# A change to a kernel

A Trainium2 kernel in raw Bass. Each change is traced through the code before it is run; then its result is given, and at the end why.

## The inputs

From the reference program:

~~~python
kernel_name = 'mk_flamingo_gated_d1_seqx_r4_3ad631'
~~~

The reference program's inputs, by name, type and shape:

~~~text
x: float32 [8, 512, 256]
ctx_1024: float32 [8, 1024, 256]
g_xattn: float32 [1]
g_ffn: float32 [1]
L0_xattn_Wq1: float32 [256, 256]
L0_xattn_Wk1: float32 [256, 256]
L0_xattn_Wv1: float32 [256, 256]
L0_xattn_Wq2: float32 [256, 256]
L0_xattn_Wk2: float32 [256, 256]
L0_xattn_Wv2: float32 [256, 256]
L0_xattn_fc1_w: float32 [256, 256]
L0_xattn_fc1_b: float32 [256]
L0_xattn_fc2_w: float32 [256, 256]
L0_xattn_fc2_b: float32 [256]
L0_xattn_ln1_g: float32 [256]
L0_xattn_ln1_b: float32 [256]
L0_xattn_ln2_g: float32 [256]
L0_xattn_ln2_b: float32 [256]
L0_xattn_ln3_g: float32 [256]
L0_xattn_ln3_b: float32 [256]
L0_ffn_Wr: float32 [256, 8]
L0_ffn_W1: float32 [8, 256, 1024]
L0_ffn_b1: float32 [8, 1024]
L0_ffn_W2: float32 [8, 1024, 256]
L0_ffn_b2: float32 [8, 256]
~~~

## The kernel

This version passes the check below. Parts that the changes do not touch are left out, as marked.

~~~python
from contextlib import ExitStack
import concourse.bass as bass
from concourse import mybir
F32 = mybir.dt.float32
F16 = mybir.dt.float16
I32 = mybir.dt.int32
U32 = mybir.dt.uint32
ALU = mybir.AluOpType
ACT = mybir.ActivationFunctionType
AX = mybir.AxisListType
P = 128
EPS = 1e-5
MASKED = -3.0e38
# ... lines 14 to 27 stand in the diff
EMPTIED = {
# ... lines 29 to 56 stand in the diff
    def __init__(self, j, offset):
        self.j, self.offset = j, offset
    def times(self, n, plus):
        at = n * self.offset + plus
        return at if self.j is None else self.j * n + at
def flamingo_moe_kernel(nc, x, ctx_in, g_x, g_f, wq1, wk1, wv1, wq2, wk2, wv2, fc1_w, fc1_b, fc2_w, fc2_b,
                        ln1_g, ln1_b, ln2_g, ln2_b, ln3_g, ln3_b, wr, w1, b1, w2, b2, out, xs):
    B, S, D = x.shape
    SK = ctx_in.shape[1]
    E, _, F = w1.shape
    DC, QT, KT = D // P, S // P, SK // P
    FC = F // P
    T = B * S
    CAP = int(T * 1.25 / E)
    SLOTS = 2 * CAP
    ROW = xs.shape[1]
# ... lines 73 to 79 stand in the diff
    with ctx:
        def sb(name, shape, dt=F32):
            return ctx.enter_context(nc.sbuf_tensor(name, shape, dt))
# ... lines 83 to 91 left out
        W_IN = 32
        def load_expert(eng, e):
            eng.dma_start(w1_raw, w1[e].rearrange("(c p) f -> p c f", p=P)).then_inc(w_in, 16)
            eng.dma_start(w2_raw, w2[e].rearrange("(c p) d -> p c d", p=P)).then_inc(w_in, 16)
        attention(nc, locals())
        experts(nc, locals())
def mm3(pe, out, left, right, first=True, last=True):
    (lh, ll), (rh, rl) = left, right
    pe.matmul(out, lh, rh, start=first, stop=False)
    pe.matmul(out, lh, rl, start=False, stop=False)
    return pe.matmul(out, ll, rh, start=False, stop=last)
def attention(nc, g):
# ... lines 104 to 107 left out
    B, S, D, SK, E, F, DC, QT, KT, FC, T, CAP, SLOTS, ROW, TOKEN, WEIGHT, SCALE, SELF_W = (g[n] for n in (
# ... lines 109 to 111 left out
    with ExitStack() as ctx:
        def sb(name, shape, dt=F32):
            return ctx.enter_context(nc.sbuf_tensor(name, shape, dt))
# ... lines 115 to 123 left out
        key2 = sb("key2", [P, SK])
        iota_e = sb("iota_e", [P, E])
# ... lines 126 to 131 stand in the diff
        wr_sb = sb("wr_sb", [P, DC, E])
        a1 = pair("a1", [P, DC, D])
        a2 = pair("a2", [P, DC, D])
        wv1_p, wv2_p = pair("wv1", [P, DC, D]), pair("wv2", [P, DC, D])
        fc1_p, fc2_p = pair("fc1", [P, DC, D]), pair("fc2", [P, DC, D])
        b1_raw = sb("b1_raw", [E * FC + DC, P])
        gates_in = sb("gates_in", [P, 2])
        x_sb = sb("x_sb", [P, QT, D])
        xn = sb("xn", [P, QT, D])
# ... lines 141 to 147 left out
        y1 = sb("y1", [P, QT, D])
        x2 = sb("x2", [P, QT, D])
        x2T = pair("x2T", [P, DC, S])
        c_sb = sb("c_sb", [P, KT, D])
        c_p = pair("c", [P, KT, D])
# ... lines 153 to 156 left out
        p2T = pair("p2T", [P, KT, S])
        c2T = pair("c2T", [P, DC, S])
        x3 = sb("x3", [P, QT, D])
        xr = sb("xr", [P, QT, D])
        x3b = sb("x3b", [P, QT, D])
        x3T = pair("x3T", [P, DC, S])
        fh = sb("fh", [P, DC, S])
        fh_p = pair("fh", [P, DC, S])
        x4 = sb("x4", [P, QT, D])
        x4T = sb("x4T", [P, DC, S])
        rows = sb("rows", [P, QT, ROW])
# ... lines 168 to 173 stand in the diff
        top = [sb(f"top{n}", [P, QT]) for n in range(2)]
        ntop = [sb(f"ntop{n}", [P, QT]) for n in range(2)]
# ... lines 176 to 194 left out
        newly = sb("newly", [P, 2 * E])
        raw_w = {n: sm2[:, i // 2, (i % 2) * DC * D:(i % 2 + 1) * DC * D].rearrange("p (c d) -> p c d", c=DC)
                 for i, n in enumerate(("wq1", "wk1", "wq2", "wk2", "wv1", "wv2", "fc1", "fc2"))}
        wT = {n: t[:, :, 0:D] for n, t in (("wq1", fh), ("wk1", x4T))}
        wT["wq2"], wT["wk2"] = fh[:, :, D:2 * D], x4T[:, :, D:2 * D]
        blank = x3[:, 0:2, :].rearrange("p t d -> p (t d)")[:, 0:ROW]
        pool_t = [psum(f"bank_t{n}", [P, 512]) for n in range(2)]
        pool_m = [psum(f"bank_m{n}", [P, 512]) for n in range(2)]
        pool_s = [psum(f"bank_s{n}", [P, 1024]) for n in range(2)]
        banks = {"T": pool_t, "M": pool_m, "S": pool_s}
        ev = {n: sem(n) for n in SIGNALS}
        setup_in, vec_in, const_p, const_v = sem("setup_in"), sem("vec_in"), sem("const_p"), sem("const_v")
        wT_p, wT_v, a_p, a_v, gates = sem("wT_p"), sem("wT_v"), sem("a_p"), sem("a_v"), sem("gates")
        blank_out, settled = sem("blank_out"), sem("settled")
# ... lines 209 to 211 left out
        def done(name, ins):
            ins.then_inc(ev[name], unit(name))
        def need(eng, name, it, k=None):
            n, k = SIGNALS[name], SIGNALS[name] - 1 if k is None else k
            eng.wait_ge(ev[name], it.times(n * unit(name), 1 + (k + 1) * unit(name)))
        def before(eng, name, it):
            eng.wait_ge(ev[name], it.times(SIGNALS[name] * unit(name), 1))
        def live(i, step):
            return 0 <= i - LAG[step[0]] < B
        def fills_in(pool, i):
            return [(s, k) for s in ORDER if live(i, s) for k in range(FILLS[pool].get(s, 0))]
        def fill(pool, step, k, i):
            index = fills_in(pool, i).index((step, k))
            assert len(fills_in(pool, i)) % 2 == 0
            return index
        def bank_of(pool, step, k, at):
            return banks[pool][fill(pool, step, k, at[0]) % 2]
        def open_fill(pe, pool, step, k, at):
            i, j = at
# ... lines 231 to 241 stand in the diff
            else:
                number = numbers[was[1]]
            need(pe, event, Iteration(j, i - back - LAG[was[0][0]]), number)
            return banks[pool][index % 2]
        def walk(eng, body):
            def one(i, j):
# ... lines 248 to 258 stand in the diff
                if n != "dispatched":
                    eng.sem_inc(ev[n], 1)
        def settle(eng):
            eng.sem_inc(settled, 1)
# ... lines 263 to 271 left out
        def _(sp):
# ... lines 273 to 277 left out
            sp.dma_start(b1_raw[0:E * FC, :], b1.rearrange("e (c p) -> (e c) p", p=P)).then_inc(vec_in, 16)
            sp.dma_start(b1_raw[E * FC:, :], fc1_b.rearrange("(c p) -> c p", p=P)).then_inc(vec_in, 16)
            sp.dma_start(wr_sb[:], wr.rearrange("(c p) e -> p c e", p=P)).then_inc(vec_in, 16)
            for v, n in ((ln1_g, "g1"), (ln1_b, "o1"), (ln2_g, "g2"), (ln2_b, "o2"), (ln3_g, "g3"), (ln3_b, "o3"),
                         (fc2_b, "fc2_b")):
                sp.dma_start(vec[n][:], v.partition_broadcast(P)).then_inc(vec_in, 16)
# ... lines 284 to 290 stand in the diff
                    before(sp, "ctx_l", it)
                    before(sp, "ctxT_p", it)
                    done("ctx_in", sp.dma_start(c_sb[:], batch(ctx_in, it)))
# ... lines 294 to 300 stand in the diff
            sp.wait_ge(ev["x4_out"], 1 + 16 * B)
            g["load_expert"](sp, 0)
        @block.gpsimd
        def _(pool):
            credit(pool, names[4:20])
            pool.memset(ident[:], 0.0).then_inc(const_p, 1)
            pool.memset(tri[:], 1.0).then_inc(const_p, 1)
            pool.memset(ones[:], 1.0).then_inc(const_p, 1)
# ... lines 309 to 314 stand in the diff
                pool.iota(key1[:, q_seg[t]:q_seg[t] + P * (t + 1)], [[1, P * (t + 1)]], base=0, channel_multiplier=0,
                          allow_small_or_imprecise_dtypes=True).then_inc(const_p, 1)
            pool.iota(key2[:], [[1, SK]], base=0, channel_multiplier=0,
                      allow_small_or_imprecise_dtypes=True).then_inc(const_p, 1)
            pool.iota(iota_e[:], [[1, E]], base=0, channel_multiplier=0,
                      allow_small_or_imprecise_dtypes=True).then_inc(const_p, 1)
            pool.iota(slot_off[:], [[0, QT], [CAP, 2]], base=-1, channel_multiplier=0,
# ... lines 322 to 328 stand in the diff
                               pattern=[[1, P]], channel_multiplier=-1).then_inc(const_p, 1)
            for t in range(QT):
                d = key1[:, q_seg[t] + P * t:q_seg[t] + P * (t + 1)]
# ... lines 332 to 338 stand in the diff
            pool.wait_ge(gates, 1)
# ... lines 340 to 352 stand in the diff
                of = vec[offset][:].unsqueeze(1).to_broadcast([P, QT, D])
                done(scaled, pool.tensor_tensor(src[:], src[:], sc, ALU.mult))
                need(pool, scaled, it)
                done(ready, pool.tensor_tensor(dst[:], src[:], of, ALU.add))
            def step(s, it, at):
                if s == "b_ctx":
# ... lines 359 to 361 left out
                    done("ctx_l", pool.tensor_tensor(c_p[1][:], c_sb[:], c_p[0][:], ALU.subtract))
                if s == "c_x3T":
                    need(pool, "x3", it)
# ... lines 365 to 372 stand in the diff
                if s == "c_fc1":
                    for c in range(DC):
                        need(pool, "fh_h", it, c)
                        if c == 0:
# ... lines 377 to 394 stand in the diff
                    for t in range(QT):
                        for k in range(2):
                            n = 2 * t + k
# ... lines 398 to 411 stand in the diff
                    pe.wait_ge(wT_v, i - 1)
                for eb in range(DC):
# ... lines 414 to 418 left out
            nb = E * FC + DC
            pe.transpose(pool_m[0][:, 0:nb], b1_raw[:], ident[0:nb, 0:nb]).then_inc(wT_p, 1)
# ... lines 421 to 430 left out
            def part(p, *i):
                return p[0][i], p[1][i]
            def turn(src, c, tiles, pool, step, k, at):
                bank = open_fill(pe, pool, step, k, at)
                for n, t in enumerate(tiles):
                    m = pe.transpose(bank[:, n * P:(n + 1) * P], src[:, t, c * P:(c + 1) * P], ident[:])
                return m
# ... lines 438 to 465 left out
            def step(s, it, at):
# ... lines 467 to 516 left out
                if s == "b_p2T":
                    need(pe, "p2", it)
                    for k in range(KT):
                        bank = open_fill(pe, "T", s, k, at)
                        for t in range(QT):
                            m = pe.transpose(bank[:, t * P:(t + 1) * P], sm2[:, t, k * P:(k + 1) * P], ident[:])
                        done("p2T_p", m)
                if s == "c_x4T":
# ... lines 525 to 540 stand in the diff
                    for t in range(QT):
                        for d in range(DC):
                            m = pe.matmul(bank[:, t * E:(t + 1) * E], x4T[:, d, t * P:(t + 1) * P], wr_sb[:, d, :],
                                          start=d == 0, stop=d == DC - 1)
                    done("logits_p", m)
                if s == "a_p1T":
                    need(pe, "p1", it)
                    for k in range(QT):
                        bank = open_fill(pe, "T", s, k, at)
# ... lines 550 to 587 left out
        EVACUATE = {
            "b_ctx": ("T", "ctxT_p", ctxT, "ctxT_h", "ctxT_l", "s2_p"),
            "c_x3T": ("T", "x3T_p", x3T, "x3T_h", "x3T_l", "fc1_p"),
            "b_q2T": ("M", "q2T_p", q2T, "q2T_h", "q2T_l", "s2_p"),
# ... lines 592 to 619 stand in the diff
                        done(high, act.activation(dst, bank_of(pool, s, k, at)[:, 0:w], ACT.Copy))
                if s == "b_ctx":
# ... lines 622 to 628 stand in the diff
                if s == "c_fc1":
                    for c in range(DC):
                        need(act, "fc1_p", it, c)
# ... lines 632 to 637 stand in the diff
                    for t in (b0, b0 + 1):
                        done("p2", act.activation(sm2[:, t, :], sm2[:, t, :], ACT.Exp, bias=ntop[1][:, t:t + 1],
                                                  scale=SCALE, accum_out=total[1][:, t:t + 1]))
                if s == "a_s1":
                    need(act, "nmax1", it)
                    for t in range(QT):
                        o, w = q_seg[t], P * (t + 1)
                        done("p1", act.activation(sm1[:, o:o + w], sm1[:, o:o + w], ACT.Exp,
                                                  bias=ntop[0][:, t:t + 1], scale=SCALE,
# ... lines 647 to 657 left out
        def _(dve):
# ... lines 659 to 663 left out
            dve.tensor_copy(b1T[:], pool_m[0][:, 0:E * FC + DC]).then_inc(wT_v, 1)
            for n, p in (("wv1", wv1_p), ("wv2", wv2_p), ("fc1", fc1_p), ("fc2", fc2_p)):
                ins = dve.tensor_copy(p[0][:], raw_w[n])
            ins.then_inc(const_v, 1)
            dve.wait_ge(const_v, 1)
            for n, p in (("wv1", wv1_p), ("wv2", wv2_p), ("fc1", fc1_p), ("fc2", fc2_p)):
                ins = dve.tensor_tensor(p[1][:], raw_w[n], p[0][:], ALU.subtract)
            ins.then_inc(const_v, 1)
            for i, p in enumerate((a1, a2)):
                dve.wait_ge(a_p, i + 1)
                src = pool_s[i][:, 0:DC * D].rearrange("p (c d) -> p c d", c=DC)
# ... lines 675 to 681 stand in the diff
                need(dve, f"bn{n}", it)
                settle(dve)
# ... lines 684 to 695 stand in the diff
                need(dve, e, it)
                ins = dve.tensor_scalar(nz_k[n][:], bank_of("M", s, 0, at)[:, 0:tiles], 0.0, None, ALU.not_equal)
                done(nz, ins)
                need(dve, lp, it)
                ins = dve.tensor_reduce(length[n][:], bank_of("M", s, 1, at)[:, 0:tiles], AX.X, ALU.add)
# ... lines 701 to 711 left out
                need(dve, name, it, 2)
            def step(s, it, at):
# ... lines 714 to 734 stand in the diff
                    count(0, QT, s, at, it, SELF_W, key1, mask1)
                if s in ("b_s2a", "b_s2b"):
                    b0 = 0 if s == "b_s2a" else 2
# ... lines 738 to 744 left out
                        ins = dve.tensor_tensor_reduce(sm2[:, t, :], bank_of("S", s, n, at)[:], mask2[:], 1.0,
                                                       -3.4e38, ALU.add, ALU.max, top[1][:, t:t + 1])
# ... lines 747 to 764 left out
                if s == "c_fc2":
                    need(dve, "x3b", it)
                    before(dve, "x4_out", it)
                    for h in range(2):
                        need(dve, "fc2_p", it, h)
# ... lines 770 to 792 stand in the diff
                        o = (t % 2) * D
# ... lines 794 to 807 stand in the diff
                    need(dve, "route", it, r[0])
                    r[0] += 1
                if s == "c_logits":
                    need(dve, "logits_p", it)
                    ins = dve.tensor_copy(lg[:], bank_of("M", s, 0, at)[:, 0:QT * E].rearrange(
# ... lines 813 to 858 left out
def experts(nc, g):
    (w1, w2, b2, out, xs, ident, b1T, w_in, w1_raw, w2_raw) = (g[n] for n in (
        "w1", "w2", "b2", "out", "xs", "ident", "b1T", "w_in", "w1_raw", "w2_raw"))
    D, E, F, DC, FC, T, SLOTS, ROW, TOKEN, WEIGHT, CAP, W_IN = (g[n] for n in (
        "D", "E", "F", "DC", "FC", "T", "SLOTS", "ROW", "TOKEN", "WEIGHT", "CAP", "W_IN"))
    CH = 2 * P
    NCH = SLOTS // CH
    PAIR = 2 * NCH
    HF = FC // 2
    assert SLOTS % CH == 0 and E % 2 == 0
    with ExitStack() as ctx:
        def sb(name, shape, dt=F32):
            return ctx.enter_context(nc.sbuf_tensor(name, shape, dt))
# ... lines 872 to 879 left out
        xT_p = [[sb(f"sxT_{n}{h}", [P, DC, CH], F16) for h in "hl"] for n in range(2)]
# ... lines 881 to 885 left out
        bias = [sb(f"bias{n}", [P, FC]) for n in range(2)]
        zero1 = sb("zero1", [P, 1], I32)
        bank_x = [psum(f"bank_x{n}", [P, DC, CH]) for n in range(2)]
        bank_h = [psum(f"bank_h{n}", [P, 2, CH]) for n in range(4)]
        bank_y = [psum(f"bank_y{n}", [P, 2, D]) for n in range(2)]
        N = {"w_h": 4, "w_l": 4, "b2_in0": 1, "b2_in1": 1, "slot_in0": NCH, "slot_in1": NCH, "xT_f": PAIR, "xT_h": PAIR, "xT_l": PAIR,
# ... lines 892 to 894 left out
        ev = {n: sem("e_" + n) for n in N}
# ... lines 896 to 898 left out
        def done(n, ins):
            ins.then_inc(ev[n], unit(n))
        CREDIT = 64
        def upto(eng, n, j, k):
            eng.wait_ge(ev[n], j * (N[n] * unit(n)) + (CREDIT + k * unit(n)))
        def credit(eng, names):
            for n in names:
                if n != "added":
                    eng.sem_inc(ev[n], CREDIT)
# ... lines 908 to 913 left out
            def two_experts(j, last):
                for h in range(2):
                    upto(sp, "y_b", j, 2 * NCH * (h - 1))
                    done(f"b2_in{h}", sp.dma_start(b2_bc[h][:], b2[j * 2 + h].partition_broadcast(P)))
                    for c in range(NCH):
                        n = h * NCH + c
                        upto(sp, "y_w", j, 2 * n - 2)
                        upto(sp, "dest", j, 2 * n - 2)
                        done(f"slot_in{n % 2}", sp.dma_start(slot_x[n % 2][:], xs_v[j * PAIR + n]))
                        if c == 1 and not (last and h == 1):
                            upto(sp, "w_l", j, 2 * h + 2)
                            g["load_expert"](sp, j * 2 + (h + 1))
# ... lines 926 to 929 left out
        def _(pool):
# ... lines 931 to 939 left out
            def two_experts(j, last):
                for n in range(PAIR):
                    for t in range(2):
                        k = 2 * n + t
                        upto(pool, f"slot_in{n % 2}", j, n // 2 + 1)
                        upto(pool, "y_w", j, k + 1)
                        done("dest", pool.tensor_tensor(
                            dest[t][:], slot_x[n % 2][:, t, TOKEN:TOKEN + 1].bitcast(I32), zero1[:], ALU.add))
                        upto(pool, "dest", j, k + 1)
                        pool.sem_inc(zeroed, 1)
                        done("added", pool.indirect_dma_start(
                            out, bass.IndirectOffsetOnAxis(ap=dest[t][:].bitcast(U32), axis=0), ys[t][:], None,
                            compute_op=ALU.add, oob_is_err=True))
                        if n % NCH == 2 and t == 0 and not (last and n > NCH):
                            split_low(j, n // NCH + 1)
                        pool.wait_ge(ev["added"], j * (16 * 2 * PAIR) + 16 * (k + 1))
                        pool.sem_inc(ev["ys_free"], 1)
# ... lines 957 to 961 left out
        def _(pe):
            credit(pe, names[8:12])
            def turn(j, n):
                upto(pe, f"slot_in{n % 2}", j, n // 2 + 1)
                upto(pe, "xT_l", j, n - 1)
                for d in range(DC):
                    for t in range(2):
# ... lines 969 to 978 stand in the diff
                    for b in range(HF):
                        k = n * HF + b
                        upto(pe, "hid_l", j, k - 3)
                        bank = bank_h[k % 4]
                        for f2 in range(2):
                            f = 2 * b + f2
                            for d in range(DC):
                                fs = slice(f * P, (f + 1) * P)
# ... lines 987 to 992 stand in the diff
                            if t == 0 and f % 2 == 0:
                                upto(pe, "hid_l", j, n * HF + f // 2 + 1)
                            ts = slice(t * P, (t + 1) * P)
                            m = mm3(pe, bank_y[n % 2][:, t, :],
# ... lines 997 to 1002 stand in the diff
            def split_high(j, h):
                act.wait_ge(w_in, j * (2 * W_IN) + W_IN * (h + 1))
                upto(act, "y_f", j, NCH * (h - 1))
                done("w_h", act.activation(w1_p[h % 2][0][:], w1_raw, ACT.Copy))
                done("w_h", act.activation(w2_p[h % 2][0][:], w2_raw, ACT.Copy))
                done("bias", act.activation(bias[h % 2][:], b1T[:, bass.ds((j * 2 + h) * FC, FC)], ACT.Copy))
            def two_experts(j, last):
                for n in range(PAIR):
# ... lines 1011 to 1019 stand in the diff
                        upto(act, "hid_l", j, k - 1)
                        for f2 in range(2):
                            f = 2 * b + f2
# ... lines 1023 to 1043 stand in the diff
                        if b == 0:
                            upto(dve, "y_f", j, n - 1)
                        fs = slice(2 * b, 2 * b + 2)
                        done("hid_h", dve.tensor_copy(hid_p[n % 2][0][:, fs, :], hid[b % 2][:]))
# ... lines 1048 to 1053 stand in the diff
                    for t in range(2):
                        k = 2 * n + t
                        done("y_b", dve.tensor_tensor(yb[t][:], bank_y[n % 2][:, t, :], b2_bc[h][:], ALU.add))
                        upto(dve, "y_b", j, k + 1)
                        upto(dve, "ys_free", j, k - 1)
                        choice = (n % NCH * 2 + t) // (CAP // P)
# ... lines 1060 to 1065 stand in the diff
        'L0_ffn_Wr', 'L0_ffn_W1', 'L0_ffn_b1', 'L0_ffn_W2', 'L0_ffn_b2']
def kernel(**inputs):
# ... lines 1068 to 1081 left out
    xs = nc.dram_tensor("slot_rows", (slots, d + 4), _mybir.dt.float32, kind="Internal").ap()
# ... lines 1083 to 1085 left out
~~~

## The check

Each version is built for the chip and then run in the instruction-level simulator with its race detector on. The run must end, and the outputs must be finite and agree with the reference within bounds. A version can fail by a data race, a semaphore race, a deadlock, NaN or inf, wrong values, a read of memory that it has not written, or a refusal by the build. The simulator fills memory that was never written with NaN and refuses most reads of bytes that still belong to an earlier tile. The race detector takes semaphore waits and drains, with what follows from them, as order. Queue order serves between TensorE's matmuls and transposes, except in the row-tile case below; on another engine it does not order a compute instruction's write after an earlier compute instruction's read, whatever the distance. It also counts as data races, when nothing orders them, two engines on one PSUM bank and 32-partition quadrant, reads included; two matmuls from different row tiles of one tiling mode into one bank and quadrant; and two Pool instructions in which different Q7 cores both read or both write the same 16 partitions, the cores being counted from each operand's start partition. A wait on an engine's compute instruction covers its earlier compute instructions. Most reads of SBUF or PSUM bytes last written under another tensor's name are refused, padding included.

## Change 1, to the kernel above

~~~diff
--- before.py
+++ after.py
@@ -14,14 +14,15 @@
 NEVER = 1.0e9
 SKIP = 30000.0
 ORDER = [
-    "b_ctx", "c_x3T", "b_q2T", "a_ln0", "c_fc1", "b_len", "a_xnT", "b_s2a", "c_fc2", "b_s2b", "c_ln3",
-    "a_q1T", "a_len", "a_s1", "b_p2T", "c_x4T", "b_c2T", "c_logits", "a_p1T", "c_rank", "a_c1T", "b_z2",
-    "b_ln2", "a_z1", "c_slots", "a_ln1", "a_x2T", "c_gone",
+    "b_q2T", "b_ctx", "a_xnT", "b_len", "a_q1T", "b_s2a", "d_send", "c_x3T", "a_len", "b_s2b", "c_fc1",
+    "a_s1", "c_fc2", "a_p1T", "c_n3", "a_c1T", "b_p2T", "c_x4", "a_z1", "c_n4", "a_n1", "b_c2T0", "b_c2T1",
+    "c_x4T", "b_z2", "a_x2T", "z_ln0", "c_logits", "b_n2", "z_n0", "c_rank", "c_slots",
 ]
-LAG = {"a": 0, "b": 1, "c": 2}
+LAG = {"z": 0, "a": 1, "b": 2, "c": 3, "d": 4}
+DEPTH = max(LAG.values())
 FILLS = {
     "T": {"b_ctx": 4, "c_x3T": 2, "a_xnT": 2, "b_p2T": 8, "c_x4T": 2, "a_p1T": 4, "a_x2T": 2},
-    "M": {"b_q2T": 2, "c_fc1": 2, "b_len": 2, "c_fc2": 2, "a_q1T": 2, "a_len": 2, "b_c2T": 2,
+    "M": {"b_q2T": 2, "c_fc1": 2, "b_len": 2, "c_fc2": 2, "a_q1T": 2, "a_len": 2, "b_c2T0": 1, "b_c2T1": 1,
           "c_logits": 1, "a_c1T": 2, "c_rank": 1, "b_z2": 2, "a_z1": 2},
     "S": {"b_s2a": 2, "b_s2b": 2, "a_s1": 2},
 }
@@ -29,28 +30,29 @@
     "b_ctx": ("ctxT_l", range(4)), "c_x3T": ("x3T_l", range(2)), "a_xnT": ("xnT_l", range(2)),
     "b_p2T": ("p2T_l", range(8)), "c_x4T": ("x4T", range(2)), "a_p1T": ("p1T_l", range(4)),
     "a_x2T": ("x2T_l", range(2)), "b_q2T": ("q2T_l", range(2)), "c_fc1": ("fh", range(2)),
-    "c_fc2": ("y3", range(2)), "a_q1T": ("q1T_l", range(2)), "b_c2T": ("c2T_l", range(2)),
+    "c_fc2": ("y3", range(2)), "a_q1T": ("q1T_l", range(2)), "b_c2T0": ("c2T_l", [0]),
+    "b_c2T1": ("c2T_l", [1]),
     "c_logits": ("logits", [0]), "a_c1T": ("c1T_l", range(2)), "c_rank": ("route", [6]),
     "b_z2": ("y2", [1, 3]), "a_z1": ("y1", [1, 3]), "b_s2a": ("sm2", [0, 1]), "b_s2b": ("sm2", [2, 3]),
     "a_s1": ("sm1", [2, 3]), "b_len": (("nz2", "len2"), None), "a_len": (("nz1", "len1"), None),
 }
 SIGNALS = {
     "x_in": 1, "ctx_in": 1, "xr_in": 1, "x4_out": 1, "dispatched": 8,
-    "bn0": 4, "mv0": 1, "ve0": 1, "rstd0": 1, "xn": 1, "xn_h": 1, "xn_l": 1,
+    "bn0": 4, "mv0": 1, "ve0": 1, "rstd0": 1, "nm0": 1, "nb0": 1, "xn": 1, "xn_h": 1, "xn_l": 1,
     "xnT_p": 2, "xnT_h": 2, "xnT_l": 2, "q1T_p": 2, "q1T_h": 2, "q1T_l": 2,
     "e1_p": 1, "nz1": 1, "len1_p": 1, "len1": 1, "mask1": 1, "inv1": 3,
     "s1_p": 2, "sm1": 4, "nmax1": 1, "p1": 4, "p1T_p": 4, "p1T_h": 4, "p1T_l": 4,
     "c1T_p": 2, "c1T_h": 2, "c1T_l": 2, "z1_p": 2, "y1": 4,
-    "bn1": 4, "mv1": 1, "ve1": 1, "rstd1": 1, "yn1": 1, "yg1": 1, "x2": 1,
+    "bn1": 4, "mv1": 1, "ve1": 1, "rstd1": 1, "nm1": 1, "nb1": 1, "yn1": 1, "yg1": 1, "x2": 1,
     "x2T_p": 2, "x2T_h": 2, "x2T_l": 2,
     "ctx_h": 1, "ctx_l": 1, "ctxT_p": 4, "ctxT_h": 4, "ctxT_l": 4,
     "q2T_p": 2, "q2T_h": 2, "q2T_l": 2, "e2_p": 1, "nz2": 1, "len2_p": 1, "len2": 1, "mask2": 1,
     "inv2": 3, "s2_p": 4, "sm2": 4, "nmax2": 2, "p2": 4, "p2T_p": 8, "p2T_h": 8, "p2T_l": 8,
     "c2T_p": 2, "c2T_h": 2, "c2T_l": 2, "z2_p": 2, "y2": 4,
-    "bn2": 4, "mv2": 1, "ve2": 1, "rstd2": 1, "yn2": 1, "yg2": 1, "x3": 1,
+    "bn2": 4, "mv2": 1, "ve2": 1, "rstd2": 1, "nm2": 1, "nb2": 1, "yn2": 1, "yg2": 1, "x3": 1,
     "x3b": 1, "x3T_p": 2, "x3T_h": 2, "x3T_l": 2, "fc1_p": 2, "fh": 2, "fh_h": 2, "fh_l": 2,
-    "fc2_p": 2, "y3": 2, "bn3": 4, "mv3": 1, "ve3": 1, "rstd3": 1, "yn3": 1, "yg3": 1, "yb3": 1, "x4": 1,
-    "bn4": 4, "mv4": 1, "ve4": 1, "rstd4": 1, "rowx": 1, "x4T_p": 2, "x4T": 2,
+    "fc2_p": 2, "y3": 2, "bn3": 4, "mv3": 1, "ve3": 1, "rstd3": 1, "nm3": 1, "nb3": 1, "yn3": 1, "yg3": 1, "xro": 1, "x4": 1,
+    "bn4": 4, "mv4": 1, "ve4": 1, "rstd4": 1, "nm4": 1, "nb4": 1, "rowx": 1, "x4T_p": 2, "x4T": 2,
     "logits_p": 1, "logits": 1, "route": 12, "gap": 1, "gate": 1, "rank_p": 1, "slots": 1, "rows_gone": 1,
 }
 class Iteration:
@@ -73,7 +75,7 @@
     TOKEN, WEIGHT = D, D + 1
     SCALE = 1.0 / 4.0
     SELF_W = P * QT * (QT + 1) // 2
-    assert D == 256 and S == 512 and SK == 1024 and E == 8 and CAP % P == 0 and B > 2
+    assert D == 256 and S == 512 and SK == 1024 and E == 8 and CAP % P == 0 and B > DEPTH
     q_seg = [P * t * (t + 1) // 2 for t in range(QT)]
     k_seg = [P * (t * QT - t * (t - 1) // 2) for t in range(QT)]
     ctx = ExitStack()
@@ -126,6 +128,7 @@
         slot_off = sb("slot_off", [P, QT, 2])
         neg_half = sb("neg_half", [P, QT])
         eps = sb("eps", [P, QT])
+        neg_one = sb("neg_one", [P, QT])
         token = sb("token", [P, QT])
         taken = sb("taken", [P, 2 * E], F16)
         vec = {n: sb(n + "_bc", [P, D]) for n in ("g1", "o1", "g2", "o2", "g3", "o3", "fc2_b")}
@@ -168,6 +171,8 @@
         stat = [sb(f"stat{n}", [P, QT, 6]) for n in range(5)]
         mv = [sb(f"mv{n}", [P, QT, 2]) for n in range(5)]
         ve = [sb(f"ve{n}", [P, QT]) for n in range(5)]
+        nm = [sb(f"nm{n}", [P, QT]) for n in range(5)]
+        nb = [sb(f"nb{n}", [P, QT]) for n in range(5)]
         rstd = [sb(f"rstd{n}", [P, QT]) for n in range(5)]
         nz_k = [sb("nz_k1", [P, QT], F16), sb("nz_k2", [P, KT], F16)]
         length = [sb(f"length{n}", [P, 1]) for n in range(2)]
@@ -231,11 +236,12 @@
             index = fill(pool, step, k, i)
             if index >= 2:
                 was, back = fills_in(pool, i)[index - 2], 0
-            elif i > 0:
-                was, back = fills_in(pool, i - 1)[index - 2], 1
-                assert j is None or was == fills_in(pool, i)[index - 2]
             else:
-                return banks[pool][index % 2]
+                back = next((n for n in range(1, i + 1) if fills_in(pool, i - n)), None)
+                if back is None:
+                    return banks[pool][index % 2]
+                was = fills_in(pool, i - back)[index - 2]
+                assert j is None or (back == 1 and was == fills_in(pool, i)[index - 2])
             event, numbers = EMPTIED[was[0]]
             if was[0] == "b_len" or was[0] == "a_len":
                 event, number = event[was[1]], 0
@@ -248,11 +254,11 @@
                 for s in ORDER:
                     if live(i, s):
                         body(s, Iteration(j, i - LAG[s[0]]), (i, j))
-            for i in (0, 1):
+            for i in range(DEPTH):
                 one(i, None)
-            with eng.Fori(0, B - 2) as j:
-                one(2, j)
-            for i in (B, B + 1):
+            with eng.Fori(0, B - DEPTH) as j:
+                one(DEPTH, j)
+            for i in range(B, B + DEPTH):
                 one(i, None)
         def credit(eng, names):
             for n in names:
@@ -284,7 +290,7 @@
             sp.dma_start(gates_in[:, 0:1], g_x.partition_broadcast(P)).then_inc(vec_in, 16)
             sp.dma_start(gates_in[:, 1:2], g_f.partition_broadcast(P)).then_inc(vec_in, 16)
             def step(s, it, at):
-                if s == "a_ln0":
+                if s == "z_ln0":
                     before(sp, "xn", it)
                     done("x_in", sp.dma_start(x_sb[:], batch(x, it)))
                 if s == "b_ctx":
@@ -294,7 +300,7 @@
                 if s == "c_x3T":
                     before(sp, "x4", it)
                     done("xr_in", sp.dma_start(xr[:], batch(x, it)))
-                if s == "c_ln3":
+                if s == "c_x4":
                     need(sp, "x4", it)
                     done("x4_out", sp.dma_start(out_rows(it), x4[:]))
             walk(sp, step)
@@ -309,6 +315,7 @@
             pool.memset(blank, 0.0).then_inc(const_p, 1)
             pool.memset(neg_half[:], -0.5).then_inc(const_p, 1)
             pool.memset(eps[:], EPS).then_inc(const_p, 1)
+            pool.memset(neg_one[:], -1.0).then_inc(const_p, 1)
             pool.memset(taken[:], 0.0).then_inc(const_p, 1)
             pool.memset(rows[:], 0.0).then_inc(const_p, 1)
             for t in range(QT):
@@ -322,7 +329,7 @@
                       allow_small_or_imprecise_dtypes=True).then_inc(const_p, 1)
             pool.iota(token[:], [[P, QT]], base=0, channel_multiplier=1,
                       allow_small_or_imprecise_dtypes=True).then_inc(const_p, 1)
-            pool.wait_ge(const_p, 12 + QT)
+            pool.wait_ge(const_p, 13 + QT)
             pool.affine_select(out=ident[:], in_=ident[:], compare_op=ALU.not_equal, fill=1.0, base=0,
                                pattern=[[-1, P]], channel_multiplier=1).then_inc(const_p, 1)
             pool.affine_select(out=tri[:], in_=tri[:], compare_op=ALU.is_ge, fill=0.0, base=0,
@@ -332,7 +339,7 @@
                 pool.affine_select(out=d, in_=d, compare_op=ALU.is_ge, fill=NEVER, base=0, pattern=[[-1, P]],
                                    channel_multiplier=1).then_inc(const_p, 1)
             pool.iota(blank[:, TOKEN:TOKEN + 1].bitcast(I32), [[0, 1]], base=T, channel_multiplier=1).then_inc(const_p, 1)
-            pool.wait_ge(const_p, 15 + 2 * QT)
+            pool.wait_ge(const_p, 16 + 2 * QT)
             pool.dma_start(xs.rearrange("(c p) d -> p c d", p=P),
                            blank.unsqueeze(1).to_broadcast([P, E * SLOTS // P, ROW])).then_inc(blank_out, 16)
             pool.dma_start(out[T:T + P, :], blank[:, 0:D]).then_inc(blank_out, 16)
@@ -340,13 +347,16 @@
             pool.wait_ge(vec_in, 16 * 12)
             for n in ("g3", "o3"):
                 pool.tensor_scalar(vec[n][:], vec[n][:], tanh_g[:, 0:1], None, ALU.mult).then_inc(const_p, 1)
-            pool.wait_ge(const_p, 17 + 2 * QT)
-            pool.wait_ge(blank_out, 32)
+            pool.wait_ge(const_p, 18 + 2 * QT)
             def norm_rstd(n, it):
                 need(pool, f"mv{n}", it)
                 done(f"ve{n}", pool.tensor_tensor(ve[n][:], mv[n][:, :, 1], eps[:], ALU.add))
+                done(f"nm{n}", pool.tensor_tensor(nm[n][:], mv[n][:, :, 0], neg_one[:], ALU.mult))
                 need(pool, f"ve{n}", it)
                 done(f"rstd{n}", pool.tensor_tensor(rstd[n][:], ve[n][:], neg_half[:], ALU.pow))
+                need(pool, f"nm{n}", it)
+                need(pool, f"rstd{n}", it)
+                done(f"nb{n}", pool.tensor_tensor(nb[n][:], nm[n][:], rstd[n][:], ALU.mult))
             def affine(n, it, src, dst, scale, offset, scaled, ready):
                 need(pool, f"yn{n}", it)
                 sc = vec[scale][:].unsqueeze(1).to_broadcast([P, QT, D])
@@ -365,8 +375,9 @@
                     before(pool, "y3", it)
                     fb = vec["fc2_b"][:].unsqueeze(1).to_broadcast([P, QT, D])
                     done("x3b", pool.tensor_tensor(x3b[:], x3[:], fb, ALU.add))
-                if s == "a_ln0":
+                if s == "z_ln0":
                     norm_rstd(0, it)
+                if s == "z_n0":
                     need(pool, "xn_h", it)
                     before(pool, "c1T_p", it)
                     done("xn_l", pool.tensor_tensor(xn_p[1][:], xn[:], xn_p[0][:], ALU.subtract))
@@ -377,18 +388,28 @@
                             before(pool, "fc2_p", it)
                         done("fh_l", pool.tensor_tensor(fh_p[1][:, c, :], fh[:, c, :], fh_p[0][:, c, :],
                                                         ALU.subtract))
-                if s == "c_ln3":
+                    need(pool, "xr_in", it)
+                    before(pool, "x4", it)
+                    ob = vec["o3"][:].unsqueeze(1).to_broadcast([P, QT, D])
+                    done("xro", pool.tensor_tensor(xr[:], xr[:], ob, ALU.add))
+                if s == "c_fc2":
                     norm_rstd(3, it)
-                    affine(3, it, x4, x4, "g3", "o3", "yg3", "yb3")
+                if s == "c_n3":
+                    need(pool, "yn3", it)
+                    sc = vec["g3"][:].unsqueeze(1).to_broadcast([P, QT, D])
+                    done("yg3", pool.tensor_tensor(x4[:], x4[:], sc, ALU.mult))
+                if s == "c_x4":
                     norm_rstd(4, it)
-                if s == "b_ln2":
+                if s == "a_z1":
+                    norm_rstd(1, it)
+                if s == "a_n1":
+                    before(pool, "y2", it)
+                    affine(1, it, y1, x2, "g1", "o1", "yg1", "x2")
+                if s == "b_z2":
                     norm_rstd(2, it)
+                if s == "b_n2":
                     affine(2, it, x3, x3, "g2", "o2", "yg2", "x3")
-                if s == "a_ln1":
-                    norm_rstd(1, it)
-                    before(pool, "y2", Iteration(it.j, it.offset))
-                    affine(1, it, y1, x2, "g1", "o1", "yg1", "x2")
-                if s == "c_slots":
+                if s == "d_send":
                     need(pool, "slots", it)
                     need(pool, "rowx", it)
                     settle(pool)
@@ -398,14 +419,19 @@
                             done("dispatched", pool.indirect_dma_start(
                                 xs, bass.IndirectOffsetOnAxis(ap=slot[:, n:n + 1].bitcast(U32), axis=0),
                                 rows[:, t, :], None, bounds_check=E * SLOTS - 1, oob_is_err=False))
-                if s == "c_gone":
-                    pool.wait_ge(ev["dispatched"], it.times(16 * 2 * QT, 16 * 2 * QT))
+                if s == "c_n4":
+                    SENT = 16 * 2 * QT
+                    if it.j is not None or it.offset > 0:
+                        pool.wait_ge(ev["dispatched"], it.times(SENT, 0))
+                    else:
+                        pool.wait_ge(blank_out, 32)
                     pool.sem_inc(ev["rows_gone"], 1)
             walk(pool, step)
+            pool.wait_ge(ev["dispatched"], 16 * 2 * QT * B)
         @block.tensor
         def _(pe):
             credit(pe, names[20:40])
-            pe.wait_ge(const_p, 13 + QT)
+            pe.wait_ge(const_p, 14 + QT)
             pe.wait_ge(setup_in, 16 * 8)
             for i, n in enumerate(("wq1", "wk1", "wq2", "wk2")):
                 if i >= 2:
@@ -525,16 +551,16 @@
                     need(pe, "rowx", it)
                     for c in range(DC):
                         done("x4T_p", turn(rows, c, range(QT), "T", s, c, at))
-                if s == "b_c2T":
+                if s in ("b_c2T0", "b_c2T1"):
+                    c = int(s[-1])
                     need(pe, "ctx_l", it)
-                    for c in range(DC):
-                        bank = open_fill(pe, "M", s, c, at)
-                        for k in range(KT):
-                            if c == 0:
-                                need(pe, "p2T_l", it, k)
-                            m = mm3(pe, bank[:], part(c_p, slice(None), k, slice(c * P, (c + 1) * P)),
-                                    part(p2T, slice(None), k, slice(None)), k == 0, k == KT - 1)
-                        done("c2T_p", m)
+                    bank = open_fill(pe, "M", s, 0, at)
+                    for k in range(KT):
+                        if c == 0:
+                            need(pe, "p2T_l", it, k)
+                        m = mm3(pe, bank[:], part(c_p, slice(None), k, slice(c * P, (c + 1) * P)),
+                                part(p2T, slice(None), k, slice(None)), k == 0, k == KT - 1)
+                    done("c2T_p", m)
                 if s == "c_logits":
                     need(pe, "x4T", it)
                     bank = open_fill(pe, "M", s, 0, at)
@@ -592,28 +618,33 @@
             "a_xnT": ("T", "xnT_p", xnT, "xnT_h", "xnT_l", "s1_p"),
             "a_q1T": ("M", "q1T_p", q1T, "q1T_h", "q1T_l", "s1_p"),
             "b_p2T": ("T", "p2T_p", p2T, "p2T_h", "p2T_l", "c2T_p"),
-            "b_c2T": ("M", "c2T_p", c2T, "c2T_h", "c2T_l", "z2_p"),
+            "b_c2T0": ("M", "c2T_p", c2T, "c2T_h", "c2T_l", "z2_p"),
+            "b_c2T1": ("M", "c2T_p", c2T, "c2T_h", "c2T_l", "z2_p"),
             "a_p1T": ("T", "p1T_p", p1T, "p1T_h", "p1T_l", "c1T_p"),
             "a_c1T": ("M", "c1T_p", c1T, "c1T_h", "c1T_l", "z1_p"),
             "a_x2T": ("T", "x2T_p", x2T, "x2T_h", "x2T_l", "q2T_p"),
         }
+        def number(s, k):
+            return 1 if s == "b_c2T1" else k
         def where(s, k, t):
             if s == "b_ctx":
                 return t[:, k // 2, (k % 2) * 512:(k % 2 + 1) * 512], 512
             if s == "a_p1T":
                 w = P * (QT - k)
                 return t[:, k_seg[k]:k_seg[k] + w], w
-            return t[:, k, :], 512
+            return t[:, number(s, k), :], 512
         @block.scalar
         def _(act):
             credit(act, names[40:70])
             act.wait_ge(vec_in, 16 * 12)
             act.activation(tanh_g[:], gates_in[:], ACT.Tanh).then_inc(gates, 1)
+            NORMS = {"z_n0": (0, x_sb, xn, "xn"), "a_n1": (1, y1, y1, "yn1"), "b_n2": (2, x3, x3, "yn2"),
+                     "c_n3": (3, x4, x4, "yn3"), "c_n4": (4, x4, rows, "rowx")}
             def step(s, it, at):
                 if s in EVACUATE:
                     pool, filled, t, high, _, reader = EVACUATE[s]
                     for k in range(FILLS[pool][s]):
-                        need(act, filled, it, k)
+                        need(act, filled, it, number(s, k))
                         if k == 0:
                             before(act, reader, it)
                         dst, w = where(s, k, t[0])
@@ -622,7 +653,20 @@
                     need(act, "ctx_in", it)
                     before(act, "c2T_p", it)
                     done("ctx_h", act.activation(c_p[0][:], c_sb[:], ACT.Copy))
-                if s == "a_xnT":
+                for ln, (n, src, dst, ready) in NORMS.items():
+                    if s == ln:
+                        need(act, f"nb{n}", it)
+                        if n == 0:
+                            before(act, "y1", it)
+                            before(act, "xn_l", it)
+                            before(act, "xnT_p", it)
+                        if n == 4:
+                            need(act, "rows_gone", it)
+                        for t in range(QT):
+                            m = act.activation(dst[:, t, 0:D], src[:, t, :], ACT.Identity, bias=nb[n][:, t:t + 1],
+                                               scale=rstd[n][:, t:t + 1])
+                        done(ready, m)
+                if s == "z_n0":
                     need(act, "xn", it)
                     before(act, "c1T_p", it)
                     done("xn_h", act.activation(xn_p[0][:], xn[:], ACT.Copy))
@@ -632,6 +676,9 @@
                         before(act, "fh_l", it)
                         done("fh", act.activation(fh[:, c, :], bank_of("M", s, c, at)[:], ACT.Relu,
                                                   bias=b1T[:, E * FC + c:E * FC + c + 1]))
+                        need(act, "fh", it, c)
+                        before(act, "fc2_p", it)
+                        done("fh_h", act.activation(fh_p[0][:, c, :], fh[:, c, :], ACT.Copy))
                 if s in ("b_s2a", "b_s2b"):
                     b0 = 0 if s == "b_s2a" else 2
                     need(act, "nmax2", it, b0 // 2)
@@ -675,7 +722,7 @@
                 dve.tensor_copy(p[0][:], src).then_inc(const_v, 1)
                 dve.wait_ge(const_v, 3 + i)
                 dve.tensor_tensor(p[1][:], src, p[0][:], ALU.subtract).then_inc(a_v, 1)
-            dve.wait_ge(const_p, 17 + 2 * QT)
+            dve.wait_ge(const_p, 18 + 2 * QT)
             def norm_stats(n, it, src, width):
                 for t in range(QT):
                     done(f"bn{n}", dve.bn_stats(stat[n][:, t, :], src[:, t, 0:width]))
@@ -684,12 +731,6 @@
                 for t in range(QT):
                     ins = dve.bn_aggr(mv[n][:, t, :], stat[n][:, t, :])
                 done(f"mv{n}", ins)
-            def normalise(n, it, src, dst, ready):
-                need(dve, f"rstd{n}", it)
-                for t in range(QT):
-                    ins = dve.tensor_scalar(dst[:, t, 0:D], src[:, t, :], mv[n][:, t, 0:1], rstd[n][:, t:t + 1],
-                                            ALU.subtract, ALU.mult)
-                done(ready, ins)
             def count(n, tiles, s, at, it, width, key, mask):
                 e, nz, lp, ln, mk = ("e1_p", "nz1", "len1_p", "len1", "mask1") if n == 0 else \
                     ("e2_p", "nz2", "len2_p", "len2", "mask2")
@@ -714,21 +755,14 @@
                 if s in EVACUATE:
                     pool, _, t, high, low, _ = EVACUATE[s]
                     for k in range(FILLS[pool][s]):
-                        need(dve, high, it, k)
+                        need(dve, high, it, number(s, k))
                         dst, w = where(s, k, t[1])
                         hi, _ = where(s, k, t[0])
                         ins = dve.tensor_tensor(dst, bank_of(pool, s, k, at)[:, 0:w], hi, ALU.subtract)
                         done(low, ins)
-                if s == "a_ln0":
+                if s == "z_ln0":
                     need(dve, "x_in", it)
                     norm_stats(0, it, x_sb, D)
-                    before(dve, "y1", it)
-                    before(dve, "xn_l", it)
-                    normalise(0, it, x_sb, xn, "xn")
-                if s == "c_fc1":
-                    for c in range(DC):
-                        need(dve, "fh", it, c)
-                        done("fh_h", dve.tensor_copy(fh_p[0][:, c, :], fh[:, c, :]))
                 if s == "b_len":
                     count(1, KT, s, at, it, SK, key2, mask2)
                 if s == "a_len":
@@ -770,23 +804,20 @@
                         src = bank_of("M", s, h, at)[:].rearrange("p (t d) -> p t d", t=2)
                         ins = dve.tensor_tensor(x4[:, 2 * h:2 * h + 2, :], src, x3b[:, 2 * h:2 * h + 2, :], ALU.add)
                         done("y3", ins)
-                if s == "c_ln3":
                     need(dve, "y3", it)
                     norm_stats(3, it, x4, D)
-                    normalise(3, it, x4, x4, "yn3")
-                    need(dve, "yb3", it)
-                    need(dve, "xr_in", it)
+                if s == "c_x4":
+                    need(dve, "yg3", it)
+                    need(dve, "xro", it)
                     done("x4", dve.tensor_tensor(x4[:], x4[:], xr[:], ALU.add))
                     need(dve, "x4", it)
                     norm_stats(4, it, x4, D)
-                    before(dve, "rows_gone", it)
-                    normalise(4, it, x4, rows, "rowx")
                 if s in ("b_z2", "a_z1"):
                     n, z, y, res, dst = (1, "z2_p", "y2", x2, x3) if s == "b_z2" else (0, "z1_p", "y1", xn, y1)
                     invert(n, it, "p2" if n else "p1")
                     if n:
-                        before(dve, "x3T_p", Iteration(it.j, it.offset))
-                        before(dve, "x3b", Iteration(it.j, it.offset))
+                        before(dve, "x3T_p", it)
+                        before(dve, "x3b", it)
                     for t in range(QT):
                         if t % 2 == 0:
                             need(dve, z, it, t // 2)
@@ -794,14 +825,8 @@
                         ins = dve.scalar_tensor_tensor(dst[:, t, :], bank_of("M", s, t // 2, at)[:, o:o + D],
                                                        inv[n][:, t:t + 1], res[:, t, :], ALU.mult, ALU.add)
                         done(y, ins)
-                if s == "b_ln2":
-                    need(dve, "y2", it)
-                    norm_stats(2, it, x3, D)
-                    normalise(2, it, x3, x3, "yn2")
-                if s == "a_ln1":
-                    need(dve, "y1", it)
-                    norm_stats(1, it, y1, D)
-                    normalise(1, it, y1, y1, "yn1")
+                    need(dve, y, it)
+                    norm_stats(2 if n else 1, it, dst, D)
                 r = [0]
                 def link(ins):
                     done("route", ins)
@@ -969,10 +994,9 @@
                         m = pe.transpose(bank_x[n % 2][:, d, t * P:(t + 1) * P],
                                          slot_x[n % 2][:, t, d * P:(d + 1) * P], ident[:])
                 done("xT_f", m)
-            with pe.Fori(0, E // 2) as j:
+            def two_experts(j, last):
                 for n in range(PAIR):
                     h = n // NCH
-                    turn(j, n)
                     if n % NCH == 0:
                         upto(pe, "w_l", j, 2 * h + 2)
                     upto(pe, "xT_l", j, n + 1)
@@ -987,6 +1011,8 @@
                                 m = mm3(pe, bank[:, f2, :], (w1_p[h][0][:, d, fs], w1_p[h][1][:, d, fs]),
                                         (xT_p[n % 2][0][:, d, :], xT_p[n % 2][1][:, d, :]), d == 0, d == DC - 1)
                         done("h_f", m)
+                    if not (last and n == PAIR - 1):
+                        turn(j, n + 1)
                     upto(pe, "y_b", j, 2 * n - 2)
                     for t in range(2):
                         for f in range(FC):
@@ -997,6 +1023,10 @@
                                     (hid_p[n % 2][0][:, f, ts], hid_p[n % 2][1][:, f, ts]),
                                     (w2_p[h][0][:, f, :], w2_p[h][1][:, f, :]), f == 0, f == FC - 1)
                     done("y_f", m)
+            turn(0, 0)
+            with pe.Fori(0, E // 2 - 1) as j:
+                two_experts(j, False)
+            two_experts(E // 2 - 1, True)
         @block.scalar
         def _(act):
             credit(act, names[12:14])
@@ -1011,9 +1041,6 @@
                     h = n // NCH
                     if n % NCH == 0:
                         upto(act, "bias", j, h + 1)
-                    upto(act, "xT_f", j, n + 1)
-                    upto(act, "h_f", j, HF * (n - 1))
-                    done("xT_h", act.activation(xT_p[n % 2][0][:], bank_x[n % 2][:], ACT.Copy))
                     for b in range(HF):
                         k = n * HF + b
                         upto(act, "h_f", j, k + 1)
@@ -1023,21 +1050,29 @@
                             m = act.activation(hid[b % 2][:, f2, :], bank_h[k % 4][:, f2, :], ACT.Gelu,
                                                bias=bias[h][:, f:f + 1])
                         done("gelu", m)
+                    if not (last and n == PAIR - 1):
+                        slots_high(j, n + 1)
                     if n % NCH == 2 and not (last and h == 1):
                         split_high(j, h + 1)
+            def slots_high(j, n):
+                upto(act, "xT_f", j, n + 1)
+                upto(act, "h_f", j, HF * (n - 1))
+                done("xT_h", act.activation(xT_p[n % 2][0][:], bank_x[n % 2][:], ACT.Copy))
             split_high(0, 0)
+            slots_high(0, 0)
             with act.Fori(0, E // 2 - 1) as j:
                 two_experts(j, False)
             two_experts(E // 2 - 1, True)
         @block.vector
         def _(dve):
             credit(dve, names[14:])
-            with dve.Fori(0, E // 2) as j:
+            def slots_low(j, n):
+                upto(dve, "xT_h", j, n + 1)
+                done("xT_l", dve.tensor_tensor(xT_p[n % 2][1][:], bank_x[n % 2][:], xT_p[n % 2][0][:],
+                                               ALU.subtract))
+            def two_experts(j, last):
                 for n in range(PAIR):
                     h = n // NCH
-                    upto(dve, "xT_h", j, n + 1)
-                    done("xT_l", dve.tensor_tensor(xT_p[n % 2][1][:], bank_x[n % 2][:], xT_p[n % 2][0][:],
-                                                   ALU.subtract))
                     for b in range(HF):
                         k = n * HF + b
                         upto(dve, "gelu", j, k + 1)
@@ -1048,6 +1083,8 @@
                         upto(dve, "hid_h", j, k + 1)
                         done("hid_l", dve.tensor_tensor(hid_p[n % 2][1][:, fs, :], hid[b % 2][:],
                                                         hid_p[n % 2][0][:, fs, :], ALU.subtract))
+                    if not (last and n == PAIR - 1):
+                        slots_low(j, n + 1)
                     upto(dve, "y_f", j, n + 1)
                     if n % NCH == 0:
                         upto(dve, f"b2_in{h}", j, 1)
@@ -1060,6 +1097,10 @@
                         done("y_w", dve.tensor_scalar(ys[t][:], yb[t][:],
                                                       slot_x[n % 2][:, t, WEIGHT + choice:WEIGHT + choice + 1], None,
                                                       ALU.mult))
+            slots_low(0, 0)
+            with dve.Fori(0, E // 2 - 1) as j:
+                two_experts(j, False)
+            two_experts(E // 2 - 1, True)
 _INS = ['x', 'ctx_1024', 'g_xattn', 'g_ffn', 'L0_xattn_Wq1', 'L0_xattn_Wk1', 'L0_xattn_Wv1', 'L0_xattn_Wq2',
         'L0_xattn_Wk2', 'L0_xattn_Wv2', 'L0_xattn_fc1_w', 'L0_xattn_fc1_b', 'L0_xattn_fc2_w', 'L0_xattn_fc2_b',
         'L0_xattn_ln1_g', 'L0_xattn_ln1_b', 'L0_xattn_ln2_g', 'L0_xattn_ln2_b', 'L0_xattn_ln3_g', 'L0_xattn_ln3_b',
~~~

### Trace

1. Hunks in order.
- ORDER, LAG, DEPTH: the walk goes from lags 0..2 to 0..4, with steps z, a, b, c, d.
- FILLS and EMPTIED: `b_c2T` becomes `b_c2T0` and `b_c2T1` on M banks.
- SIGNALS: adds `nm*`, `nb*` and `xro`; drops `yb3`.
- SBUF: adds `neg_one`, `nm`, `nb`, each [P, 4] fp32 and small.
- `open_fill` and `walk`: general depth.
- SP: step names change.
- Pool setup: one memset more, const_p thresholds +1, and `pool.wait_ge(blank_out, 32)` leaves its place before the walk.
- Pool steps: the norm products, `xro`, and `d_send` with the `dispatched` waits moved to `c_n4`, where the blank_out wait now stands.
- PE: the c2T split.
- ScalarE: the normalisations and `fh_h`.
- VectorE: loses those, and its statistics move.
- Experts: `turn`, `slots_high` and `slots_low` run one chunk ahead.

2. Fill counts. Per z/a/b/c, T has 0/8/12/4, M has 0/8/8/6, S has 0/2/4/0. Every sum is even, so the parity assert holds at any i. At i=0 nothing fills. At i=1 index 0 looks back to i=0, which is empty, so `back` is None and the walk has no earlier fill of the bank. At i=4 in the loop, `back` is 1 and i=3 has the same list, since z and d fill nothing. `b_c2T1` uses k=0 for its bank and `number` 1 for its signal, matching `("c2T_l", [1])`.

3. const_p. Memsets: ident, tri, ones, blank, neg_half, eps, neg_one, taken, rows = 9. Iotas: QT + 4. The total is 13+QT, as waited. Then ident, tri, QT selects and the blank iota give 16+2QT, and g3 and o3 give 18+2QT. All three thresholds agree.

4. Is `mv` or `nb` overwritten while still read? For n=0, DVE writes mv0 again after `x_in`, which SP issues after `before(sp, "xn", it)`; xn follows nb0, which follows nm0 and rstd0. For n=1, y1 needs z1_p, and PE passed `x2` of the batch before. For n=2 there are `before(dve, "x3T_p", it)` and `x3b`. For n=3, DVE itself waited on yg3 after yn3. For n=4, DVE waited on logits, which follow x4T and rowx. These close.

5. Can `a_n1` deadlock on `before(pool, "y2", it)`? At trip i it needs y2 of batch i-2, made by `b_z2` later in the same trip on DVE. Up to there DVE needs c2T_h, from ScalarE, and the c_x4T chain, whose rowx needs rows_gone, issued by Pool in the earlier `c_n4`. ScalarE's `a_n1` needs nb1, from Pool in `a_z1`, earlier again. No cycle.

6. Rows. `c_n4` of batch b waits dispatched ≥ 256·... with SENT = 16·2·4 = 128, hence 128·b; `d_send` of batch b-1 stands earlier in the same trip. The ScalarE write of rows waits `rows_gone`; the DVE writes to rows follow logits, which follow rowx. The scatter into xs for batch 0 is at i=4, after the blank_out wait at i=3. Closed for `xs`. (The stray "256" above is replaced by 128·b.)

7. Who else depended on the moved blank_out wait? `blank = x3[:, 0:2, :]...[:, 0:ROW]` with ROW = 260 is x3's own bytes: all of t=0 and four columns of t=1. Two Pool-queue DMAs read it: the fill of `xs` and `out[T:T + P, :]`, each incrementing blank_out by 16. Before the change Pool stopped on 32 ahead of the walk, and everything DVE puts into x3 depends on Pool signals made in the walk (xn_l, x2), so those reads were ordered ahead.

8. Now the wait is in `c_n4`, offset 0, which is trip i=3 as c has lag 3. The first x3 write is `b_z2`, lag 2, at trip i=2: `dve.scalar_tensor_tensor(dst[:, t, :], ...)` with dst = x3, t=0 onward. Its waits are p2-derived inv2, `before` x3T_p and x3b, each met by the credit of 1 for batch 0, z2_p, and M-bank data. Does any carry blank_out? z2_p leads back to c2T, x2T, x2 (Pool, trip 1, `a_n1`), xn_l and nb0 (Pool, trip 0). Each of those Pool instructions comes after the DMA issue in queue order, but none after blank_out ≥ 32. The Trainium skill's DMA page says a DMA's data movement is known finished only at its full completion increment; a Pool instruction issued later says nothing of it. No printed DVE, PE or ScalarE line waits on blank_out; the left-out lines of those queues cannot be read.

9. Do other writes of x3 come under the same gap? Yes: ScalarE's yn2 and Pool's yg2 and x3 in `b_n2`, also trip 2, before Pool reaches `c_n4` at trip 3. Pool's later wait cannot order writes already made. In practice the DMAs may well be over by then, so values need not change, but the detector judges by waits.

10. `fh_h` on ScalarE: waits fh, then `before` fc2_p; fh_l on Pool waits fh_h, and the next fh waits fh_l. Closed. `xn` writes wait y1, xn_l and xnT_p. `xro` waits xr_in, and DVE's x4 waits xro; SP reloads xr after x4. Closed.

11. Experts. `turn(j, PAIR)` waits slot_in0 at NCH+1, the next pair's first. The slot load of chunk n+1 waits y_w 2n, chunk n-1 finished, so PE turning ahead of y(n) does not cycle. bank_x reuse waits xT_l of chunk n-1, and xT_p reuse waits h_f of the chunk before. The last call skips the extra turn on all three engines. Closed.

12. Weighing. The only opening found is the pair of DMAs reading x3's bytes as `blank` against the trip-2 writes of x3. It holds on every schedule, since no wait joins them. The semaphore counts, banks and order elsewhere close. The forecast is a data race on x3 reported at the first `b_z2`, with the reservation that a left-out wait could cover it.

Verdict before the run: it fails with a data race (chance of passing: 14 in 100).

### Result

The version failed with a data race.

~~~text
RaceCondition: Single-core race (core 0)
WRITE(x3) without proper synchronization with prior op READ(x3) that updates blank_out to 16, but this WRITE only waited on blank_out >= 0. The prior op is SDMA packets on SWDGE queue 0 (qPoolDynamic) engines 0,1,2,3,4,5,6,7,8,9,10,11,12,13,14,15 (#0 on engine 0).
Prior Instruction I-210 :  PL DMACopy wait:S[const_p]>=24 out=[dt.float32@slot_rows_set:[[260, 128], [33280, 80], [1, 260]]] in=[dt.float32@x3_set:[[1024, 128], [0, 80], [1, 260]]] queue=qPoolDynamic mode=Copy oob_is_err=True cce_op=AluOpType.bypass single_packet=False ant_dge_precooked=False  update:S[blank_out]+=16
Current Instruction I-4555 : DVE TensorScalarPtr wait:S[z2_p]>=2 out=[dt.float32@x3_set:[[1024, 128], [1, 256]]] in=[dt.float32@bank_m0_set:[[512, 128], [1, 256]], dt.float32@inv1_set:[[4, 128], [1, 1]], dt.float32@x2_set:[[1024, 128], [1, 256]]] op0=AluOpType.mult reverse0=False op1=AluOpType.add reverse1=False apply_transpose=False is_tensor_scalar_addr=False is_scalar_tensor_tensor=True is_tensor_tensor_scan=False negate_second_output=False  update:S[y2]++1
~~~

## Trying a fix

Steps 7 and 8 found it: I-210 is the fill of `xs` reading `blank`, x3's own bytes, and I-4555 is the `b_z2` write, holding only z2_p>=2. A repair can put blank_out>=32 ahead of batch 0's first x3 write; DVE's `b_z2` is the latest place that does.

~~~diff
--- before.py
+++ after.py
@@ -819,4 +819,6 @@
                         before(dve, "x3T_p", it)
                         before(dve, "x3b", it)
+                        if it.j is None and it.offset == 0:
+                            dve.wait_ge(blank_out, 32)
                     for t in range(QT):
                         if t % 2 == 0:
~~~

Batch 0 has `it.j` None and offset 0, so DVE waits for both blank DMAs before its first x3 write. ScalarE's yn2 follows through mv2 and nb2, and Pool's yg2 and x3 follow yn2. Both DMAs are issued before the walk and need nothing from `b_z2`, so no cycle arises. Pool's wait in `c_n4` still guards `xs`. The remaining risk is a second fault that the first race hid, perhaps in left-out lines. Chance of passing: 83 in 100.

The patched version passed the check.

The pass confirms that DVE's wait in `b_z2` of batch 0 orders both DMAs' reads before the x3 writes; the patched version was not run on a chip. It cures the fault: both DMAs read `blank`, so both counts are needed. It gives up only the overlap of those DMAs with DVE's work from that point. A wait in Pool's `a_n1` of batch 0, ahead of `x2`, should also do, by way of PE's wait on `x2`, which stands in left-out lines; it was not run.

## Why change 1 failed

The deciding rule is on the Trainium skill's DMA page: only the full completion increment shows that a DMA is finished, so later issue on Pool proves nothing. Before the change, Pool's wait ahead of the walk protected x3, because the first x3 write could be reached only through Pool signals given in the walk.

On a chip the filler rows, token index included, could therefore take x3 data; how likely that is was not run.

The trace in hindsight. Steps 7 and 8 decided it, and the message confirms the pair that step 12 named. Step 6 corrects its own stray 256 to 128·b, and the const_p count of 16+2·QT equals the 24 in the message. Step 8 left open that a left-out line might wait on blank_out; the result settles this, since the write had waited only on blank_out >= 0. Steps 4 and 6 lean partly on left-out lines, for PE's wait on `x2` and for the DVE writes to `rows`. The patched version's pass shows no second fault behind the first.

To carry over. When a wait on a DMA's completion is moved later, list every buffer that DMA reads or writes, aliases under another name included. Check that each engine's first later write to the bytes it reads, and each engine's first later read or write of the bytes it writes, are still ordered after a wait for that completion, on whichever engine the wait stands.
